# A change to a kernel

A Trainium2 kernel in raw Bass. Each change is traced through the code before it is run; then its result is given, and at the end why.

## The inputs

From the reference program:

~~~python
kernel_name = 'mk_gnn_resnorm_d2_gnn_r8_8e4340'
~~~

The reference program's inputs, by name, type and shape:

~~~text
x: float32 [6250, 256]
src: int32 [106250]
dst: int32 [106250]
edge_attr_256: float32 [106250, 256]
L0_gnn_W1: float32 [256, 256]
L0_gnn_b1: float32 [256]
L0_gnn_W2: float32 [256, 256]
L0_gnn_b2: float32 [256]
L0_gnn_bn1_gamma: float32 [256]
L0_gnn_bn1_beta: float32 [256]
L0_gnn_bn1_mean: float32 [256]
L0_gnn_bn1_var: float32 [256]
L0_gnn_bn2_gamma: float32 [256]
L0_gnn_bn2_beta: float32 [256]
L0_gnn_bn2_mean: float32 [256]
L0_gnn_bn2_var: float32 [256]
L1_gnn_W1m: float32 [256, 256]
L1_gnn_b1m: float32 [256]
L1_gnn_W2m: float32 [256, 256]
L1_gnn_b2m: float32 [256]
L1_gnn_W1u: float32 [256, 512]
L1_gnn_b1u: float32 [512]
L1_gnn_W2u: float32 [512, 256]
L1_gnn_b2u: float32 [256]
L1_gnn_gamma: float32 [256]
L1_gnn_beta: float32 [256]
~~~

## The kernel

This version passes the check below. Parts that the changes do not touch are left out, as marked.

~~~python
from collections import namedtuple
from contextlib import ExitStack
import numpy as np
import concourse.bass as bass
from concourse import mybir
ALU = mybir.AluOpType
ACT = mybir.ActivationFunctionType
AX_X = mybir.AxisListType.X
F32 = mybir.dt.float32
F32R = mybir.dt.float32r
I32 = mybir.dt.int32
P = 128
D = 256
KD = D // P
TILES = 8
PAIRS = TILES // 2
GROUP = TILES * P
WIN = 80
CHUNK = 242
BLK = 2
ROUND = 16
PER_ROUND = ROUND // PAIRS
ERING = 8
AHEAD = 3
# ... lines 25 to 27 left out
RSQRT_GUESS = 1597463007.0
VT = ["L0_b1", "L0_b2", "bn1_gamma", "bn1_beta", "bn1_mean", "bn1_var",
# ... lines 30 to 50 stand in the diff
    g0=(None, -16, -7, 0, 4), v1=(None, -13, -4, 4, 11), g=(None, -14, -6, 0, 8), w0=(None, -12, -1, 5, 11),
    w1=(None, -11, -1, NO, NO), r=(None, -11, -2, 1, 5), dev0=(None, -7, NO, NO, NO), dev1=(None, -6, NO, NO, NO),
    t=(-16, -6, 0, 1, 5), s=(-14, -5, 0, 3, 6), ss=(-12, -4, 0, 3, 8), nb=(NO, -1, 1, NO, NO), o=(-7, 0, 0, NO, NO),
    rows=(NO, NO, NO, 14, 18), out=(-8, -3, 8, 13, 19))
LAST_SUMS = 7
# ... lines 56 to 62 stand in the diff
    for i in range(first):
        for s in range(ROUND):
# ... lines 65 to 77 left out
def known(n):
    return isinstance(n, int)
def build(nc, x, xT, src, dst, edge, edgeT, w1T, w2T, w1m, w2mT, w1u, w2u, vt, vr, out):
    N = x.shape[0]
    E = edge.shape[0]
    full = E // GROUP
    G = -(-E // GROUP)
    M = G * PAIRS
# ... lines 86 to 88 left out
    R = N // CHUNK
    ROUNDS = R + 1
    left = N - R * CHUNK
    C = R + 2
# ... lines 93 to 97 left out
    chunks = [(c * CHUNK, CHUNK) for c in range(R)] + [(R * CHUNK, left - ENDING), (N - ENDING, ENDING)]
# ... lines 99 to 110 left out
    def due_a(stage, i, s):
        return due(stage, A_AT, STAGES_A, LAST_A, i, s)
# ... lines 113 to 117 left out
    def ending(c):
        return known(c) and c >= R
    def apart_b(c):
        return known(c) and c >= R - 1
    def rows_of(c):
        return (span(c)[1], 1) if ending(c) else (span(c)[1] // BLK, BLK)
    def span(c):
        return chunks[c] if known(c) else (c * CHUNK, CHUNK)
    def nodes(c):
        n0, w = span(c)
# ... lines 128 to 130 left out
    def degrees_last(c):
        return known(c) and c == R - 1
    def later(c):
        return not known(c) or 0 < c < R
# ... lines 135 to 137 left out
    z_dram = nc.dram_tensor("z_scratch", [G, P, AHEAD * D], F32, kind="Internal").ap()
    with ExitStack() as ctx:
        def sb(name, shape, dt=F32):
            return ctx.enter_context(nc.sbuf_tensor(name, shape, dt))
        def sem(name):
            return ctx.enter_context(nc.semaphore(name))
        def sems(name, n):
            return [sem(f"{name}{i}") for i in range(n)]
        bank = [ctx.enter_context(nc.psum_tensor(f"bank{i}", [P, 512], F32)) for i in range(8)]
# ... lines 147 to 153 left out
        with ExitStack() as first:
            def sb_first(name, shape):
                return first.enter_context(nc.sbuf_tensor(name, shape, F32))
            ez_sb = [sb_first(f"ez{s}", [P, KD, AHEAD * P]) for s in range(2)]
            zc_sb = [sb_first(f"zc{s}", [P, AHEAD * D]) for s in range(2)]
            w1T_sb, w2T_sb = sb_first("w1T_sb", [P, KD, D]), sb_first("w2T_sb", [P, KD, D])
# ... lines 160 to 176 left out
        ones = sb("ones", [P, P])
        ident = sb("ident", [P, P])
        w1m_sb = sb("w1m_sb", [P, KD, D])
        w2u_sb = sb("w2u_sb", [P, KH, D])
        xt_x = w2u_sb[:, 0:KD, 0:left]
        wmu_sb = sb("wmu_sb", [P, KD, H2])
        bmu_hi, bmu_lo = (sb(n, [1, H2], F32R) for n in ("bmu_hi", "bmu_lo"))
        vt_sb = sb("vt_sb", [P, len(VT), KD])
# ... lines 185 to 190 stand in the diff
        nb_n = sb("nb_n", [P, BLK])
        small_n = Small(st_n, mv_n, ve_n, rs_n, nt_n, nb_n)
        some, some_x = sb("some", [1, CHUNK], F32R), sb("some_x", [1, left], F32R)
        small_x = [Small(sb(f"st_x{e}", [P, 1, 6]), sb(f"mv_x{e}", [P, 2, 2]), sb(f"ve_x{e}", [P, 2]),
                         sb(f"rs_x{e}", [P, 2]), sb(f"nt_x{e}", [P, 2]), sb(f"nb_x{e}", [P, 1])) for e in range(2)]
        node = sb("node", [P, 11, 2 * D])
        def by_feature(i, of=KD):
            half = node[:, i:i + of // KD, 0:KD * CHUNK]
# ... lines 199 to 209 stand in the diff
            return m_all[:, 6 * e + i, :, 0:chunks[R + e][1]]
        def message_rows(e, i, half):
            return m_all[:, 6 * e + i, half:half + 1, 0:D]
        def tiles_a(c):
            if not ending(c):
# ... lines 215 to 223 stand in the diff
        def tiles_b(c):
            if not ending(c):
                return last_b if apart_b(c) else nodes_b
            e = c - R
            n0 = chunks[c][0] - R * CHUNK
# ... lines 229 to 231 left out
        def small(c):
            return small_x[c - R] if ending(c) else small_n
# ... lines 234 to 241 left out
        def vec(name, k):
            return vt_sb[:, VT.index(name), k:k + 1]
        def row(name, rows, blocks):
            i = len(VR) if name == "b2u" else VR.index(name)
            return vr_sb[0:rows, i, :].unsqueeze(1).broadcast_to([rows, blocks, D])
        win_in, vt_in, w1m_in, consts_in = map(sem, ("win_in", "vt_in", "w1m_in", "consts_in"))
        src_first, ends_in = sem("src_first"), sems("ends_in", 2)
        consts_made = sem("consts_made")
        tiny = sem("tiny")
        win_ready, win_spread, extent_ready, counted, general_made = map(
            sem, ("win_ready", "win_spread", "extent_ready", "counted", "general_made"))
        ends_ready, lists_turned, lists_made = map(sem, ("ends_ready", "lists_turned", "lists_made"))
        bn_made, acc_zero, w_fused, w_kept = map(sem, ("bn_made", "acc_zero", "w_fused", "w_kept"))
        e_in, m_in = sems("e_in", ERING), sems("m_in", ROUND)
        ez_in, z_out = sems("ez_in", 2), sems("z_out", 2)
        z_kept0, z_kept, z_put = map(sem, ("z_kept0", "z_kept", "z_put"))
        e_moved = sem("e_moved")
# ... lines 259 to 271 stand in the diff
        xa_x_in, xb_x_in, x_dev = sems("xa_x_in", 3), sems("xb_x_in", 3), sems("x_dev", 2)
        eps_added, rooted, x_x1, x_o = map(sem, ("eps_added", "rooted", "x_x1", "x_o"))
        def dev_a(c):
            return (x_dev[c - R], 0) if ending(c) else (a_dev, DEV_A * c)
# ... lines 276 to 287 left out
        def nodes_T(array, c):
            n0, w = chunks[c]
            return array.rearrange("(k p) n -> p k n", p=P)[:, :, n0:n0 + w]
        def node_rows(array, c):
            n0, w = chunks[c]
# ... lines 293 to 296 left out
        def z_bank(s):
            return bank[4 + s % ZBANKS]
        def e_bank(s):
# ... lines 300 to 305 stand in the diff
        def w_bank(c):
            return v_bank(c, 0)
# ... lines 308 to 321 left out
        def _(sp):
            sp.dma_start(src_0[:], src[0:2 * GROUP].rearrange("(g p u) -> p g u", p=P, u=TILES)).then_inc(src_first, 16)
            sp.dma_start(vt_sb[:], vt).then_inc(vt_in, 16)
            for n in range(ERING):
                sp.dma_start(e_sb[n], edge_rows(n)).then_inc(e_in[n], 16)
                if n == 1:
                    sp.dma_start(w1m_sb[:], w1m.rearrange("(k p) m -> p k m", p=P)).then_inc(w1m_in, 16)
                if n in (1, 5):
                    g = n // PAIRS
                    sp.dma_start(ez_sb[g][:], edge_columns(g, TILES - AHEAD, TILES)).then_inc(ez_in[g], 16)
# ... lines 332 to 335 left out
            sp.dma_start(vr_sb[:, 0:len(VR), :], vr.partition_broadcast(P)).then_inc(consts_in, 16)
            def load_again(n):
# ... lines 338 to 341 left out
                if j == 2:
                    sp.wait_ge(z_out[g % 2], 16 * (g // 2 + 1))
# ... lines 344 to 349 stand in the diff
                    sp.wait_ge(e_moved, n + 1)
                    sp.dma_start(e_sb[n % ERING], edge_rows(n + ERING)).then_inc(e_in[n % ERING], 16)
                if j == 0 and 1 <= g < G - 1:
# ... lines 353 to 362 stand in the diff
                    if j < 3:
                        sp.wait_ge(z_made, 3 * g + j + 1)
# ... lines 365 to 367 left out
            def node_a(i, s):
                if (i, s) == (0, ROUND - 1):
                    sp.dma_start(xt_x, xT.rearrange("(k p) n -> p k n", p=P)[:, :, R * CHUNK:N]).then_inc(xt_x_in, 16)
                for c in due_a("xt", i, s):
                    if c:
                        sp.wait_ge(a_h, c)
                        sp.wait_ge(a_xc, c)
                    else:
                        sp.wait_ge(lists_turned, 4)
                    sp.dma_start(xt_n[:], nodes_T(xT, c)).then_inc(xt_in, 16)
                for c in due_a("xab", i, s):
                    rows, t = rows_of(c)[0], tiles_a(c)
                    sp.wait_ge(a_xab, 2 * (c + 1))
                    sp.dma_start(node_rows(xa_dram, c), t.xa[0:rows, :, :]).then_inc(xab_out, 16)
# ... lines 382 to 385 left out
            def node_b(i, s):
# ... lines 387 to 397 left out
                for c in due_b("xb", i, s):
# ... lines 399 to 402 left out
                    sp.dma_start(t.xb[0:rows, :, :], node_rows(xb_dram, c)).then_inc(loaded, 16)
                for c in due_b("out", i, s):
# ... lines 405 to 408 left out
                    sp.dma_start(node_rows(out, c), tiles_b(c).o[0:rows_of(c)[0], :, :]).then_inc(o_out, 16)
# ... lines 410 to 413 left out
            def load_weights():
                sp.wait_ge(a_h, C)
                sp.wait_ge(a_xc, C)
                sp.dma_start(w2u_sb[:], w2u.rearrange("(k p) m -> p k m", p=P)).then_inc(w2u_in, 16)
# ... lines 418 to 425 stand in the diff
                load_weights()
                for n in range(M):
                    edges_second(n)
                for n in range(B_END + 1):
                    node_b(*divmod(n, ROUND))
            with sp.Else():
                for n in range(A_END + 1):
                    edges_first(n)
# ... lines 434 to 439 stand in the diff
                    node_b(*divmod(n, ROUND))
            sp.wait_ge(o_out, 16 * C)
        @block.gpsimd
        def _(pool):
# ... lines 444 to 453 left out
            pool.memset(ident[:], 0.0).then_inc(consts_made, 1)
# ... lines 455 to 500 left out
        def _(act):
# ... lines 502 to 517 left out
            def keep_weights():
                act.wait_ge(w_fused, 1)
                for k in range(KD):
                    act.copy(wmu_sb[:, k, :], bank[2 + k][:]).then_inc(w_kept, 1)
            def keep_bias():
                act.wait_ge(w_fused, 2)
                act.copy(bmu_hi[:], bank[2][0:1, :]).then_inc(w_kept, 1)
            def node_a(i, s):
                for c in due_a("xc", i, s):
                    w, t = span(c)[1], tiles_a(c)
                    if ending(c):
                        act.wait_ge(xt_x_in, 16)
                        act.wait_ge(pair_summed, M - ROUND + (2 if c == R else 2 * PAIRS))
                    else:
                        act.wait_ge(xt_in, 16 * c + 16)
                    if later(c):
                        act.wait_ge(a_u, c)
# ... lines 535 to 549 stand in the diff
                    if later(c):
# ... lines 551 to 583 stand in the diff
                for half, (stage, made, done) in enumerate((("g0", b_v0, b_g0), ("g", b_v, b_g))):
                    for c in due_b(stage, i, s):
                        w, t = span(c)[1], tiles_b(c)
                        act.wait_ge(made, c + 1)
                        if later(c):
# ... lines 589 to 593 left out
                for c in due_b("o", i, s):
# ... lines 595 to 598 left out
                    for b in range(blocks):
                        act_scale = m.rs[0:rows, blocks + b:blocks + b + 1]
                        last = act.activation(t.o[0:rows, b, :], t.s[0:rows, b, :], ACT.Identity,
                                              bias=m.nb[0:rows, b:b + 1], scale=act_scale)
                    last.then_inc(b_o, 1)
            def move_edges(i, s):
# ... lines 605 to 607 left out
                act.copy(e_bank(s)[:], e_all[:, s % ERING, :]).then_inc(e_moved, 1)
            def relu(i, s):
                act.wait_ge(added, ROUND * i + s + 1)
# ... lines 611 to 617 stand in the diff
            def keep_third(i, q):
                g = PER_ROUND * i + q
                act.wait_ge(pair_summed, PAIRS * g + (2 if known(g) and g == G - 1 else PAIRS))
                act.copy(zc_sb[q % 2][:, 2 * D:3 * D], ahead_bank[1][:, 0:D]).then_inc(z_kept, 1)
            def put_z(i, s, taken):
# ... lines 623 to 628 left out
                act.copy(z_bank(s)[:, lo:2 * D], e_all[:, s % ERING, lo:2 * D]).then_inc(z_put, 1)
            def gelu(i, s):
                act.wait_ge(added, M + ROUND * i + s + 1)
                if s % PAIRS == 3 and not (known(i) and ROUND * i + s < ZBANKS):
                    act.wait_ge(pair_summed, M + ROUND * i + s - ZBANKS + 1)
# ... lines 634 to 636 left out
            def copy_sums(first, i, q):
                h = PER_ROUND * i + q
                act.wait_ge(pair_summed, first + PAIRS * h + PAIRS)
                act.copy(sum_n[q % 2][:], bank[q % 2][0:WIN, 0:D + 1]).then_inc(sum_copied, 1)
            def first_pass(i, s):
# ... lines 642 to 649 left out
                if known(i) and i * ROUND + s == M - 2:
                    act.wait_ge(z_out[q % 2], 32 * i + 16 * (q // 2))
                    keep_third(i, q)
                before = (i, q - 1) if q else (i - 1, PER_ROUND - 1)
                if j == 0 and (not known(i) or 0 <= PER_ROUND * before[0] + before[1] < G):
# ... lines 655 to 662 stand in the diff
                    if s == 11:
                        keep_bias()
                node_a(i, s)
            def second_pass(i, s):
                q, j = divmod(s, PAIRS)
# ... lines 668 to 673 left out
                before = (i, q - 2) if q >= 2 else (i - 1, q - 2 + PER_ROUND)
# ... lines 675 to 705 left out
        def _(pe):
# ... lines 707 to 724 left out
            def fuse_weights():
# ... lines 726 to 730 left out
                last.then_inc(w_fused, 1)
            def fuse_bias():
                pe.wait_ge(vt_in, 16)
                pe.wait_ge(w_kept, KD)
                for k in range(KD):
# ... lines 736 to 741 stand in the diff
                        last = pe.matmul(psum[:, i * CHUNK:i * CHUNK + w], weights[:, k, i * P:(i + 1) * P],
                                         values[:, k, 0:w], start=(k == 0), stop=(k == KD - 1))
# ... lines 744 to 760 stand in the diff
                for c in due_a("uT", i, s):
                    rows, blocks = rows_of(c)
                    pe.wait_ge(a_u, c + 1)
                    if ending(c):
                        if c == R:
                            pe.wait_ge(added, M)
# ... lines 767 to 797 stand in the diff
                for half, (stage, made) in enumerate((("v0", b_v0), ("v1", b_v))):
                    for c in due_b(stage, i, s):
                        w, t = span(c)[1], tiles_b(c)
                        if half and not ending(c):
# ... lines 802 to 814 left out
                for b in range(BLK):
                    for c in due_b(("w0", "w1")[b], i, s):
                        rows, blocks = rows_of(c)
# ... lines 818 to 838 left out
            def sum_all_windows(h, q):
                pe.sem_inc(gen_go, 1)
                with pe.Fori(0, NW) as k:
# ... lines 842 to 848 left out
                    turn_sums(bank[0], sum_n[0], True).then_inc(gen_turned, 1)
                pe.wait_ge(gen_seg, (h + 1) * NW)
                pe.sem_inc(pair_summed, PAIRS)
            def ahead(i, q, a):
                if a == 0:
                    pe.wait_ge(ez_in[q % 2], ez_used(i, q))
# ... lines 855 to 863 stand in the diff
                pe.wait_ge(act_made, ROUND * i + s + 1)
                if j % 2 == 0:
                    pe.wait_ge(sel_made, 2 * g + j // 2 + 1)
                if j == 0:
                    if not (known(g) and g < 2):
                        pe.wait_ge(acc_done, g - 1)
# ... lines 870 to 872 left out
            def turn_group(first, i, q):
                h = first + PER_ROUND * i + q
                pe.wait_ge(sum_copied, h + 1)
                if first:
                    pe.wait_ge(acc_done, h)
                    pe.wait_ge(iota_put, 1)
# ... lines 879 to 889 left out
            def sums_split(i, s):
# ... lines 891 to 895 left out
                if j == 0:
                    if known(h) and h < G + 2:
                        pe.wait_ge(acc_done, G)
# ... lines 899 to 906 left out
                if j == 3:
                    last.then_inc(pair_summed, PAIRS)
            def first_pass(i, s):
# ... lines 910 to 916 stand in the diff
                    if j == 1 and (not known(i) or PER_ROUND * i + q > 0):
                        last = turn_group(0, *before)
                    if j % 2:
                        last.then_inc(pair_summed, 2)
                if known(i) and i * ROUND + s == M:
                    turn_group(0, *before).then_inc(sum_turned, 1)
                if known(i) and i == 0:
                    if s == 6:
# ... lines 925 to 931 stand in the diff
                if not known(i) or 0 <= ROUND * earlier[0] + earlier[1] < M:
# ... lines 933 to 935 left out
                before = (i, 0) if q == 3 else (i - 1, q + 1)
# ... lines 937 to 946 left out
            def products_general(i, q):
                for j in range(3):
                    product(i, PAIRS * q + j, gen_added)
# ... lines 950 to 957 stand in the diff
                pe.wait_ge(win_ready, 1)
# ... lines 959 to 964 stand in the diff
                groups(pe, products_general, 1, ROUNDS)
# ... lines 966 to 971 left out
        def _(dve):
# ... lines 973 to 980 left out
            def apart():
                dve.sem_inc(waited, 1)
# ... lines 983 to 1044 left out
            dve.tensor_scalar(general[:], bank[4][:, 0:1], 1.0, None, ALU.min).then_inc(general_made, 1)
# ... lines 1046 to 1053 left out
            is_general = dve.value_load(general[0:1, 0:1], min_val=0, max_val=1)
            def keep_rest():
# ... lines 1056 to 1061 stand in the diff
            def selection(rel, first, i, q, pair):
                h = first + PER_ROUND * i + q
                if not pair and not (known(h) and h < 2):
                    dve.wait_ge(pair_summed, PAIRS * h - PAIRS)
# ... lines 1066 to 1070 left out
            def selection_apart(i, q, half):
                h = G + PER_ROUND * i + q
                if not half:
                    dve.wait_ge(pair_summed, PAIRS * h - PAIRS)
                    if known(h):
                        dve.wait_ge(iota_put, 1)
                g = PER_ROUND * i + q
                t0, t1 = 4 * half, 4 * half + 4
                select(q % 2, rel_u[:, t0:t1, g:g + 1] if known(g) else rel_u[:, t0:t1, bass.ds(g, 1)], t0, t1,
                       bank[2][:, 0:WIN]).then_inc(sel_made, 1)
# ... lines 1081 to 1157 left out
            def clear(c, inverse):
                degree = acc[:, KD, nodes(c)]
                dve.scalar_tensor_tensor(out=degree, in0=degree, scalar=1.0, in1=inverse, op0=ALU.min, op1=ALU.mult)
                dve.tensor_copy(acc[:, 0:KD, nodes(c)], zero[:].unsqueeze(2).broadcast_to([P, KD, span(c)[1]])
                                ).then_inc(a_clear, 1)
            def node_a(i, s):
                for c in due_a("h", i, s):
                    w, t = span(c)[1], tiles_a(c)
                    if ending(c):
                        dve.wait_ge(xt_x_in, 16)
                    else:
# ... lines 1169 to 1176 stand in the diff
                    last.then_inc(a_h, 1)
# ... lines 1178 to 1184 stand in the diff
                for c in due_a("d1", i, s):
                    w, u, (dev, n) = span(c)[1], tiles_a(c).u, dev_a(c)
                    n += 2 if degrees_last(c) else 0
# ... lines 1188 to 1208 stand in the diff
                    dve.wait_ge(a_uT, c + 1)
                    if later(c):
                        dve.wait_ge(a_x1, c)
                    sums_T = node_bank(c, 1)
                    done = n + 1 if ending(c) or degrees_last(c) else n + 4
                    for k, step in enumerate(statistics(small(c), lambda b: sums_T[0:rows, b * D:(b + 1) * D], rows, blocks)):
                        chain(step, dev, done + k)
                for stage, first in (("dev0", True), ("dev1", False)):
                    for c in due_a(stage, i, s):
                        (rows, blocks), (dev, n) = rows_of(c), dev_a(c)
                        if degrees_last(c):
                            dve.wait_ge(rooted, 1)
# ... lines 1221 to 1223 left out
                        if not first:
                            negative_mean(small(c), rows, slice(0, blocks)).then_inc(a_rs, 1)
                for c in due_a("x1", i, s):
                    if ending(c):
                        rows, m = rows_of(c)[0], small(c)
                        dve.wait_ge(rooted, c - R + 2)
                        dve.wait_ge(pair_summed, M)
# ... lines 1231 to 1256 stand in the diff
                    chain(dve.tensor_scalar(degrees[:, 0, :], acc[:, KD, nodes(c)], 1.0, None, ALU.max), dev, n + 3)
                    chain(dve.reciprocal(degrees[:, 1, :], degrees[:, 0, :]), dev, n + 4)
                    clear(c, degrees[:, 1, :])
            def node_b(i, s):
                for c in due_b("q", i, s):
# ... lines 1262 to 1264 left out
                    dve.wait_ge(acc_done, G + groups_needed(c))
# ... lines 1266 to 1273 left out
                for c in due_b("nb", i, s):
                    rows, blocks = rows_of(c)
# ... lines 1276 to 1349 left out
            def first_pass(i, s):
# ... lines 1351 to 1356 left out
                    add_edges(i, s)
                before = (i, q - 1) if q else (i - 1, PER_ROUND - 1)
# ... lines 1359 to 1370 stand in the diff
                selects = j < 2 and known(i) and by_sbuf(i, q)
                if selects:
# ... lines 1373 to 1380 left out
                if known(i) and i == 0 and s == 2:
                    dve.tensor_copy(bank[2][:, 0:WIN], iota[:]).then_inc(iota_put, 1)
                before = (i, 0) if q == 3 else (i - 1, q + 1)
# ... lines 1384 to 1390 left out
            def node_tiles_left():
                dve.wait_ge(a_clear, C)
# ... lines 1393 to 1404 stand in the diff
                groups(dve, second_pass_general, 1, ROUNDS)
                rounds(dve, node_b, *LOOP_B, B_END)
# ... lines 1407 to 1435 left out
~~~

## The check

Each version is built for the chip and then run in the instruction-level simulator with its race detector on. The run must end, and the outputs must be finite and agree with the reference within bounds. A version can fail by a data race, a semaphore race, a deadlock, NaN or inf, wrong values, a read of memory that it has not written, or a refusal by the build. The simulator fills memory that was never written with NaN and refuses most reads of bytes that still belong to an earlier tile.

## Change 1, to the kernel above

~~~diff
--- before.py
+++ after.py
@@ -30,21 +30,21 @@
       "bn2_gamma", "bn2_beta", "bn2_mean", "bn2_var", "b2m", "b2u", "b1u_lo", "b1u_hi"]
 VR = ["b1m", "gamma", "beta"]
 A_AT, B_AT = 24, 30
-STAGES_A = dict(xt=-10, xc=0, h=0, f=1, z1=2, d0=1, d1=2, d2=3, g=4, z2=5, t=7, u=8, uT=9, st=11, dev0=12, dev1=13,
-                x1=14, x1T=15, xa=15, xb=16, x1Ts=17, xab=18, y0=18, y1=18, yr=20, y=22)
+STAGES_A = dict(xt=-10, xc=0, h=0, hx=1, z1=1, d0=1, d1=2, d2=3, g=3, z2=4, u=7, uT=8, y0=8, y1=9, st=10, dev0=11, dev1=12,
+                x1=13, yr=14, xa=15, xb=16, y=16, xab=18)
 STAGES_B = dict(xa=0, xb=8, over=-1, q=0, v0=3, g0=4, v1=7, g=8, w0=11, w1=12, r=13, dev0=16, dev1=17, t=20, s=21, ss=24,
                 o=33, out=35)
 DEV_A, DEV_B = 17, 17
 ENDING = 80
 NO = -10 ** 6
 LAST_A = dict(
-    xc=(None, None, -10, -8, -5), h=(None, None, -10, -2, 0), f=(None, None, -10, -2, 1), z1=(None, None, -9, -1, 2),
+    xc=(None, None, -10, -8, -5), h=(None, None, -10, -1, 0), hx=(None, None, -9, -1, 1), z1=(None, None, -9, -1, 1),
     d0=(None, None, 15, NO, NO), d1=(None, None, 15, NO, NO), d2=(None, None, 15, NO, NO),
-    g=(None, None, -8, 0, 2), z2=(None, None, -7, 1, 4), t=(None, None, -5, 1, 4), u=(None, None, -5, 1, 4),
-    uT=(None, None, -5, 3, 5), st=(None, -14, -4, 3, 6), dev0=(None, -13, NO, NO, NO), dev1=(None, -12, -1, NO, NO),
-    x1=(None, -12, -1, 4, 8), x1T=(None, -11, 0, 5, 7), x1Ts=(None, -10, 1, 5, 7), y0=(None, -9, 2, 6, 8),
-    y1=(None, -9, 4, NO, NO), yr=(None, -8, 7, 9, 11), xa=(None, -10, 12, 13, 14), xb=(None, -9, 12, 13, 14),
-    degrees=(NO, NO, NO, 15, 16), xab=(None, -6, 12, 13, 14), y=(None, -4, 7, 9, 11))
+    g=(None, None, -8, 0, 2), z2=(None, None, -7, 0, 2), u=(None, None, -5, 1, 3),
+    uT=(None, None, -5, 1, 3), y0=(None, None, -4, 3, 3), y1=(None, None, -3, NO, NO),
+    st=(None, None, -4, 2, 4), dev0=(None, None, NO, NO, NO), dev1=(None, None, -1, NO, NO),
+    x1=(None, -12, 1, 7, 8), yr=(None, None, 3, 5, 6), xa=(None, -10, 12, 13, 14), xb=(None, -9, 12, 13, 14),
+    degrees=(NO, NO, NO, 15, 16), xab=(None, -6, 12, 13, 14), y=(None, -7, 3, 5, 6))
 LAST_B = dict(
     over=(None, None, -10, NO, NO),
     xa=(None, None, -9, 7, 1), xb=(None, -9, -16, -3, 1), q=(None, None, -9, -2, 0), v0=(None, -16, -6, 0, 7),
@@ -56,7 +56,7 @@
 COPIES = (None, -16, -14, -11, -6, -4, -1)
 TURNS = (-16, -14, -12, -8, -3, 0, 5)
 ADDITIONS = (-16, -14, -12, -9, -3, -2, 0)
-Tiles_a = namedtuple("Tiles_a", "xt h xc f g u x1 x1T y xa xb")
+Tiles_a = namedtuple("Tiles_a", "xt h xc g u x1 y xa xb")
 Tiles_b = namedtuple("Tiles_b", "q g2 r s o xa xb some")
 Small = namedtuple("Small", "st mv ve rs nt nb")
 def rounds(eng, body, first, stop, last):
@@ -185,6 +185,7 @@
         vr_sb = sb("vr_sb", [P, len(VR) + 1, D])
         bn_v, bn_r, bn_t2 = (sb(n, [P, 2 * KD]) for n in ("bn_v", "bn_r", "bn_t2"))
         bn_s, bn_c, bn_t = (sb(n, [P, 2, KD]) for n in ("bn_s", "bn_c", "bn_t"))
+        b1_f = sb("b1_f", [P, KD])
         st_n = sb("st_n", [P, BLK, 6])
         mv_n = sb("mv_n", [P, 2 * BLK, 2])
         ve_n, rs_n, nt_n = (sb(n, [P, 2 * BLK]) for n in ("ve_n", "rs_n", "nt_n"))
@@ -199,11 +200,12 @@
             return half.rearrange("p a (k n) -> p a k n", n=CHUNK)
         def by_node(i):
             return node[:, i, :].rearrange("p (b d) -> p b d", d=D)
-        xt_n, h_n, xc_n, f_n, g_n, u_n = (by_feature(i)[:, 0] for i in range(6))
-        x1_n, x1T_n, y_n, xa_n, xb_n = by_node(6), by_feature(7)[:, 0], by_node(8), by_node(9), by_node(10)
+        xt_n, h_n, xc_n, g_n, u_n = (by_feature(i)[:, 0] for i in (0, 1, 2, 4, 5))
+        y_n, xa_n, xb_n = by_node(8), by_node(9), by_node(10)
         q_n, g2_n, r_n, s_n, o_n = by_feature(0)[:, 0], by_feature(1, KH), by_node(3), by_node(4), by_node(5)
         xa_l, xb_l = by_node(9), by_node(10)
-        nodes_a = Tiles_a(xt_n, h_n, xc_n, f_n, g_n, u_n, x1_n, x1T_n, y_n, xa_n, xb_n)
+        nodes_a = Tiles_a(xt_n, h_n, xc_n, g_n, u_n, None, y_n, xa_n, xb_n)
+        w1c_sb = node[:, 7, :].rearrange("p (k m) -> p k m", k=KD)
         nodes_b = Tiles_b(q_n, g2_n, r_n, s_n, o_n, xa_l, xb_l, some)
         last_b = Tiles_b(q_n, g2_n, r_n, by_node(6), by_node(6), by_node(7), by_node(8), some)
         def message_slot(e, i):
@@ -215,9 +217,9 @@
                 return nodes_a
             e = c - R
             n0 = chunks[c][0] - R * CHUNK
-            h, xc, f, u = (message_slot(e, i) for i in range(4))
+            h, xc, g, u = (message_slot(e, i) for i in range(4))
             x1, xa, xb = (m_all[:, i, e:e + 1, 0:D] for i in (12, 13, 14))
-            return Tiles_a(xt_x[:, :, n0:n0 + chunks[c][1]], h, xc, f, f, u, x1, xc, message_rows(e, 4, 1), xa, xb)
+            return Tiles_a(xt_x[:, :, n0:n0 + chunks[c][1]], h, xc, g, u, x1, message_rows(e, 4, 1), xa, xb)
         def degree_rows(c):
             n0 = chunks[c][0] - R * CHUNK
             return m_all[:, 15, :, n0:n0 + chunks[c][1]]
@@ -259,13 +261,13 @@
         added, act_made, act_high, act_low, z_made = map(sem, ("added", "act_made", "act_high", "act_low", "z_made"))
         sel_made, pair_summed, sum_copied, sum_turned, acc_done = map(
             sem, ("sel_made", "pair_summed", "sum_copied", "sum_turned", "acc_done"))
-        waited, iota_put = sem("waited"), sem("iota_put")
+        waited, iota_put, last_ahead = sem("waited"), sem("iota_put"), sem("last_ahead")
         gen_go, gen_added, gen_rel, gen_sel, gen_seg, gen_copied, gen_turned, gen_acc = map(
             sem, ("gen_go", "gen_added", "gen_rel", "gen_sel", "gen_seg", "gen_copied", "gen_turned", "gen_acc"))
-        (xt_in, a_h, a_xc, a_f, a_z1, a_g, a_z2, a_t, a_u, a_uT, a_rs, a_x1, a_x1T, a_x1Ts, a_xab, a_y, a_yr, a_clear,
+        (xt_in, a_h, a_xc, a_hx, a_z1, a_g, a_z2, a_u, a_uT, a_rs, a_x1, a_xab, a_y, a_yr, a_clear,
          a_dev, xab_out, y_out) = map(sem, (
-            "xt_in", "a_h", "a_xc", "a_f", "a_z1", "a_g", "a_z2", "a_t", "a_u", "a_uT", "a_rs", "a_x1", "a_x1T",
-            "a_x1Ts", "a_xab", "a_y", "a_yr", "a_clear", "a_dev", "xab_out", "y_out"))
+            "xt_in", "a_h", "a_xc", "a_hx", "a_z1", "a_g", "a_z2", "a_u", "a_uT", "a_rs", "a_x1",
+            "a_xab", "a_y", "a_yr", "a_clear", "a_dev", "xab_out", "y_out"))
         (xa_in, xb_in, b_over, b_q, b_v0, b_v, b_g0, b_g, b_w, b_r, b_s, b_nb, b_o, b_dev, o_out) = map(sem, (
             "xa_in", "xb_in", "b_over", "b_q", "b_v0", "b_v", "b_g0", "b_g", "b_w", "b_r", "b_s", "b_nb", "b_o", "b_dev", "o_out"))
         xt_x_in, w2u_in = sem("xt_x_in"), sem("w2u_in")
@@ -300,6 +302,8 @@
             return bank[4 + s % 2]
         ahead_bank = bank[6:8]
         def node_bank(c, i):
+            if known(c) and c == R + 1 and not i:
+                return bank[(G - 2) % 2]
             return bank[(4 + 2 * (c - R) if ending(c) else 2) + i]
         def v_bank(c, half):
             return bank[4 + 2 * (c - R) + half if ending(c) else 3]
@@ -344,6 +348,10 @@
                     sp.dma_start(e_all[:, slot, D:2 * D], z_dram[g, :, 0:D]).then_inc(e_in[slot], 16)
                 if j == 3:
                     sp.dma_start(e_all[:, slot, :], z_dram[g, :, D:3 * D]).then_inc(e_in[slot], 16)
+            def store_ahead(g):
+                sp.wait_ge(z_kept0, g + 1)
+                sp.wait_ge(z_kept, g + 1)
+                sp.dma_start(z_dram[g], zc_sb[g % 2][:]).then_inc(z_out[g % 2], 16)
             def edges_first(n):
                 g, j = divmod(n, PAIRS)
                 if n + ERING < M:
@@ -353,10 +361,8 @@
                     sp.wait_ge(pair_summed, PAIRS * g)
                     sp.dma_start(ez_sb[(g + 1) % 2][:], edge_columns(g + 1, TILES - AHEAD, TILES)
                                  ).then_inc(ez_in[(g + 1) % 2], 16)
-                if j == 3 and 1 <= g <= G:
-                    sp.wait_ge(z_kept0, g)
-                    sp.wait_ge(z_kept, g)
-                    sp.dma_start(z_dram[g - 1], zc_sb[(g - 1) % 2][:]).then_inc(z_out[(g - 1) % 2], 16)
+                if j == 3 and 1 <= g < G:
+                    store_ahead(g - 1)
             def edges_second(n):
                 g, j = divmod(n, PAIRS)
                 if n + ERING < M:
@@ -418,8 +424,9 @@
             sp.wait_ge(general_made, 1)
             is_general = sp.value_load(general[0:1, 0:1], min_val=0, max_val=1)
             with sp.If(is_general > 0):
-                for n in range(PAIRS * (G + 1)):
+                for n in range(M):
                     edges_first(n)
+                store_ahead(G - 1)
                 for n in range(A_END + 1):
                     node_a(*divmod(n, ROUND))
                 prefill()
@@ -434,6 +441,8 @@
                     if n == M:
                         prefill()
                     node_a(*divmod(n, ROUND))
+                    if n == M + 7:
+                        store_ahead(G - 1)
                 load_weights()
                 for n in range(B_END + 1):
                     edges_second(n)
@@ -535,15 +544,6 @@
                     for k in range(KD):
                         last = act.activation(t.xc[:, k, 0:w], t.xt[:, k, 0:w], ACT.Identity, bias=bn_c[:, 1, k:k + 1])
                     last.then_inc(a_xc, 1)
-                for c in due_a("f", i, s):
-                    w, t = span(c)[1], tiles_a(c)
-                    act.wait_ge(a_h, c + 1)
-                    if later(c):
-                        act.wait_ge(a_z1, c)
-                    for k in range(KD):
-                        last = act.activation(t.f[:, k, 0:w], t.h[:, k, 0:w], ACT.Identity,
-                                              bias=bn_c[:, 0, k:k + 1], scale=bn_s[:, 0, k:k + 1])
-                    last.then_inc(a_f, 1)
                 for c in due_a("g", i, s):
                     w, t = span(c)[1], tiles_a(c)
                     act.wait_ge(a_z1, c + 1)
@@ -551,33 +551,22 @@
                         act.wait_ge(a_z2, c)
                     for k in range(KD):
                         last = act.activation(t.g[:, k, 0:w], node_bank(c, 0)[:, k * CHUNK:k * CHUNK + w], ACT.Gelu,
-                                              bias=vec("L0_b1", k))
+                                              bias=b1_f[:, k:k + 1])
                     last.then_inc(a_g, 1)
                 for c in due_a("x1", i, s):
                     if ending(c):
                         continue
-                    (rows, blocks), t, m = rows_of(c), tiles_a(c), small(c)
+                    (rows, blocks), m = rows_of(c), small(c)
                     act.wait_ge(a_rs, c + 1)
-                    if later(c):
-                        act.wait_ge(a_x1T, c)
-                        act.wait_ge(a_xab, 2 * c)
                     for b in range(blocks):
-                        last = act.activation(t.x1[0:rows, b, :], node_bank(c, 1)[0:rows, b * D:(b + 1) * D], ACT.Identity,
-                                              bias=m.nb[0:rows, b:b + 1], scale=m.rs[0:rows, b:b + 1])
+                        x1 = node_bank(c, 1)[0:rows, b * D:(b + 1) * D]
+                        last = act.activation(x1, x1, ACT.Identity, bias=m.nb[0:rows, b:b + 1], scale=m.rs[0:rows, b:b + 1])
                     last.then_inc(a_x1, 1)
-                for c in due_a("x1Ts", i, s):
-                    w, t = span(c)[1], tiles_a(c)
-                    act.wait_ge(a_x1T, c + 1)
-                    if later(c):
-                        act.wait_ge(a_y, c)
-                    act.copy(t.x1T[:, :, 0:w],
-                             node_bank(c, 1)[:, 0:KD * CHUNK].rearrange("p (k n) -> p k n", n=CHUNK)[:, :, 0:w]
-                             ).then_inc(a_x1Ts, 1)
             def node_b(i, s):
                 for c in due_b("over", i, s):
                     if known(c) and c == 0:
                         act.wait_ge(a_clear, C)
-                        act.wait_ge(a_yr, C)
+                        act.wait_ge(a_xab, 2 * C)
                     else:
                         act.wait_ge(b_r, c)
                     act.copy(v_bank(c, 0)[:, 0:span(c)[1]], acc[:, KD, nodes(c)]).then_inc(b_over, 1)
@@ -611,7 +600,10 @@
                 act.activation(m_sb[s], m_sb[s], ACT.Relu).then_inc(act_made, 1)
             def keep_two(i, q):
                 g = PER_ROUND * i + q
-                act.wait_ge(pair_summed, PAIRS * g + (PAIRS if known(g) and g == G - 1 else 2))
+                if known(g) and g == G - 1:
+                    act.wait_ge(last_ahead, 1)
+                else:
+                    act.wait_ge(pair_summed, PAIRS * g + 2)
                 if not (known(i) and PER_ROUND * i + q < 2):
                     act.wait_ge(z_out[q % 2], 32 * i + 16 * (q // 2))
                 act.copy(zc_sb[q % 2][:, 0:2 * D], ahead_bank[0][:]).then_inc(z_kept0, 1)
@@ -655,8 +647,8 @@
                     if not (known(i) and i * ROUND + s == M):
                         keep_third(*before)
                     copy_sums(0, *before)
-                    if known(i) and i * ROUND + s == M:
-                        keep_two(*before)
+                if known(i) and i * ROUND + s == M + 4:
+                    keep_two(*divmod(G - 1, PER_ROUND))
                 if known(i) and i == 0:
                     if s == 8:
                         keep_weights()
@@ -736,6 +728,16 @@
                     pe.matmul(bank[2][0:1, :], vec("b2m", k), w1u_sb[:, k, :], start=(k == 0), stop=(k == KD - 1))
                 pe.matmul(bank[3][:, 0:D], ones[0:1, :], b2u_row[:].rearrange("a k p -> a (k p)"), start=True, stop=True
                           ).then_inc(w_fused, 1)
+            def fuse_norms():
+                pe.wait_ge(w_kept, KD + 3)
+                pe.wait_ge(bn_made, 1)
+                for k in range(KD):
+                    pe.matmul(bank[2][:, 0:D], ones[:], w1m_sb[:, k, :], start=(k == 0), stop=(k == KD - 1))
+                for m in range(KD):
+                    for k in range(KD):
+                        last = pe.matmul(bank[2][:, D + m:D + m + 1], w1T_sb[:, k, m * P:(m + 1) * P], bn_c[:, 0, k:k + 1],
+                                         start=(k == 0), stop=(k == KD - 1))
+                last.then_inc(w_fused, 1)
             def dense(psum, weights, values, w):
                 for i in range(KD):
                     for k in range(KD):
@@ -744,17 +746,17 @@
                 return last
             def node_a(i, s):
                 for c in due_a("z1", i, s):
-                    pe.wait_ge(a_f, c + 1)
+                    pe.wait_ge(a_h, c + 1)
                     if ending(c):
                         if c == R:
                             pe.wait_ge(added, M - 1)
                         else:
-                            pe.wait_ge(z_kept0, G)
+                            pe.wait_ge(acc_done, G - 1)
                     elif later(c):
-                        pe.wait_ge(a_t, c)
+                        pe.wait_ge(a_yr, c)
                     else:
-                        pe.wait_ge(w_kept, KD + 3)
-                    dense(node_bank(c, 0), w1T_sb, tiles_a(c).f, span(c)[1]).then_inc(a_z1, 1)
+                        pe.wait_ge(w_kept, KD + 4)
+                    dense(node_bank(c, 0), w1T_sb, tiles_a(c).h, span(c)[1]).then_inc(a_z1, 1)
                 for c in due_a("z2", i, s):
                     pe.wait_ge(a_g, c + 1)
                     dense(node_bank(c, 0), w2T_sb, tiles_a(c).g, span(c)[1]).then_inc(a_z2, 1)
@@ -767,31 +769,19 @@
                         else:
                             pe.wait_ge(z_kept, G)
                     if later(c):
-                        pe.wait_ge(a_yr, c)
+                        pe.wait_ge(a_xab, 2 * c)
                     for b in range(blocks):
                         for k in range(KD):
                             last = pe.transpose(node_bank(c, 1)[0:rows, b * D + k * P:b * D + (k + 1) * P],
                                                 tiles_a(c).u[:, k, b * rows:(b + 1) * rows], ident[:])
                     last.then_inc(a_uT, 1)
-                for c in due_a("x1T", i, s):
-                    rows, blocks = rows_of(c)
-                    if ending(c):
-                        pe.wait_ge(x_x1, c - R + 1)
-                    else:
-                        pe.wait_ge(a_x1, c + 1)
-                    for b in range(blocks):
-                        for k in range(KD):
-                            last = pe.transpose(node_bank(c, 1)[:, k * CHUNK + b * rows:k * CHUNK + (b + 1) * rows],
-                                                tiles_a(c).x1[0:rows, b, k * P:(k + 1) * P], ident[0:rows, 0:rows])
-                    last.then_inc(a_x1T, 1)
                 for b in range(BLK):
                     for c in due_a(("y0", "y1")[b], i, s):
                         rows, blocks = rows_of(c)
-                        pe.wait_ge(a_x1Ts, c + 1)
                         for k in range(KD):
-                            last = pe.matmul(node_bank(c, 1)[0:rows, b * D:(b + 1) * D],
-                                             tiles_a(c).x1T[:, k, b * rows:(b + 1) * rows],
-                                             w1m_sb[:, k, :], start=(k == 0), stop=(k == KD - 1))
+                            last = pe.matmul(node_bank(c, 0)[0:rows, b * D:(b + 1) * D],
+                                             tiles_a(c).u[:, k, b * rows:(b + 1) * rows],
+                                             w1c_sb[:, k, :], start=(k == 0), stop=(k == KD - 1))
                         if b == blocks - 1:
                             last.then_inc(a_y, 1)
             def node_b(i, s):
@@ -855,9 +845,10 @@
                 if a != 1 and not (known(i) and PER_ROUND * i + q < 1):
                     pe.wait_ge(z_kept if a else z_kept0, PER_ROUND * i + q)
                 for k in range(KD):
-                    pe.matmul(ahead_bank[a // 2][:, a % 2 * D:(a % 2 + 1) * D],
-                              ez_sb[q % 2][:, k, a * P:(a + 1) * P],
-                              w1m_sb[:, k, :], start=(k == 0), stop=(k == KD - 1))
+                    last = pe.matmul(ahead_bank[a // 2][:, a % 2 * D:(a % 2 + 1) * D],
+                                     ez_sb[q % 2][:, k, a * P:(a + 1) * P],
+                                     w1m_sb[:, k, :], start=(k == 0), stop=(k == KD - 1))
+                return last
             def sums(i, s):
                 q, j = divmod(s, PAIRS)
                 g = PER_ROUND * i + q
@@ -910,7 +901,7 @@
                 q, j = divmod(s, PAIRS)
                 before = (i, q - 1) if q else (i - 1, PER_ROUND - 1)
                 if not known(i) or i * ROUND + s < M:
-                    a = (0, 2, 1, None)[j] if known(i) and PER_ROUND * i + q == G - 1 else (0, 1, None, 2)[j]
+                    a = (0, 2, None, None)[j] if known(i) and PER_ROUND * i + q == G - 1 else (0, 1, None, 2)[j]
                     if a is not None:
                         ahead(i, q, a)
                     last = sums(i, s)
@@ -925,7 +916,11 @@
                         fuse_weights()
                     if s == 9:
                         fuse_bias()
+                    if s == 14:
+                        fuse_norms()
                 node_a(i, s)
+                if known(i) and i * ROUND + s == M + 4:
+                    ahead(*divmod(G - 1, PER_ROUND), 1).then_inc(last_ahead, 1)
             def second_pass(i, s):
                 q, j = divmod(s, PAIRS)
                 earlier = (i, s - 4) if s >= 4 else (i - 1, s - 4 + ROUND)
@@ -950,8 +945,8 @@
                 pe.wait_ge(act_made, M + ROUND * i + PAIRS * (q + 1))
                 sum_all_windows(G + PER_ROUND * i + q, q)
             def banks_left():
-                pe.wait_ge(a_t, C)
                 pe.wait_ge(a_yr, C)
+                pe.wait_ge(x_x1, 2)
                 pe.wait_ge(z_kept0, G)
                 pe.wait_ge(z_kept, G)
             with pe.If(is_general > 0):
@@ -959,6 +954,7 @@
                 pe.matmul(bank[0][:, 0:G], ones[0:1, :], win_f[:], start=True, stop=True).then_inc(win_spread, 1)
                 fuse_weights()
                 fuse_bias()
+                fuse_norms()
                 groups(pe, sums_general, 1, ROUNDS)
                 rounds(pe, node_a, *LOOP_A, A_END)
                 banks_left()
@@ -1056,6 +1052,15 @@
                 dve.wait_ge(w_kept, KD + 1)
                 dve.tensor_tensor(bmu_lo[:], bank[2][0:1, :], bmu_hi[:].bitcast(F32), ALU.subtract).then_inc(w_kept, 1)
                 dve.tensor_copy(vr_sb[:, len(VR), :], bank[3][:, 0:D]).then_inc(w_kept, 1)
+            def keep_norms():
+                dve.wait_ge(w_fused, 3)
+                dve.tensor_tensor(b1_f[:], bank[2][:, D:D + KD], v["L0_b1"], ALU.add)
+                for k in range(KD):
+                    dve.scalar_tensor_tensor(out=w1c_sb[:, k, :], in0=bank[2][:, 0:D], scalar=-1.0 / D, in1=w1m_sb[:, k, :],
+                                             op0=ALU.mult, op1=ALU.add)
+                for k in range(KD):
+                    last = dve.tensor_scalar(w1T_sb[:, k, :], w1T_sb[:, k, :], bn_s[:, 0, k:k + 1], None, ALU.mult)
+                last.then_inc(w_kept, 1)
             def select(s, positions, t0, t1, numbers=iota):
                 return dve.tensor_tensor(sel[s][:, t0:t1, 0:WIN], numbers[:].unsqueeze(1).broadcast_to([P, t1 - t0, WIN]),
                                          positions.broadcast_to([P, t1 - t0, WIN]), ALU.is_equal)
@@ -1169,8 +1174,7 @@
                         dve.wait_ge(xt_in, 16 * c + 16)
                     dve.wait_ge(acc_done, groups_needed(c))
                     if later(c):
-                        dve.wait_ge(a_f, c)
-                        dve.wait_ge(a_u, c)
+                        dve.wait_ge(a_z1, c)
                     for k in range(KD):
                         last = dve.scalar_tensor_tensor(out=t.h[:, k, 0:w], in0=t.xt[:, k, 0:w], scalar=2.0,
                                                         in1=acc[:, k, nodes(c)], op0=ALU.mult, op1=ALU.add)
@@ -1178,7 +1182,7 @@
                 for c in due_a("d0", i, s):
                     w, u, (dev, n) = span(c)[1], tiles_a(c).u, dev_a(c)
                     if later(c):
-                        dve.wait_ge(a_uT, c + 1 if degrees_last(c) else c)
+                        dve.wait_ge(a_y, c + 1 if degrees_last(c) else c)
                     n += 2 if degrees_last(c) else 0
                     chain(dve.tensor_scalar(u[:, 0, 0:w], acc[:, KD, nodes(c)], 1.0, None, ALU.max), dev, n + 1)
                     chain(dve.reciprocal(u[:, 1, 0:w // 2], u[:, 0, 0:w // 2]), dev, n + 2)
@@ -1188,21 +1192,24 @@
                     chain(dve.reciprocal(u[:, 1, w // 2:w], u[:, 0, w // 2:w]), dev, n + 3)
                 for c in due_a("d2", i, s):
                     clear(c, tiles_a(c).u[:, 1, 0:span(c)[1]])
-                for c in due_a("t", i, s):
-                    w, h = span(c)[1], tiles_a(c).h
-                    dve.wait_ge(a_z2, c + 1)
+                for c in due_a("hx", i, s):
+                    w, t = span(c)[1], tiles_a(c)
+                    dve.wait_ge(a_h, c + 1)
                     dve.wait_ge(a_xc, c + 1)
-                    dve.tensor_tensor(h[:, :, 0:w],
-                                      node_bank(c, 0)[:, 0:KD * CHUNK].rearrange("p (k n) -> p k n", n=CHUNK)[:, :, 0:w],
-                                      h[:, :, 0:w], ALU.add).then_inc(a_t, 1)
+                    for k in range(KD):
+                        last = dve.scalar_tensor_tensor(out=t.xc[:, k, 0:w], in0=t.h[:, k, 0:w], scalar=bn_s[:, 1, k:k + 1],
+                                                        in1=t.xc[:, k, 0:w], op0=ALU.mult, op1=ALU.add)
+                    last.then_inc(a_hx, 1)
                 for c in due_a("u", i, s):
                     w, t = span(c)[1], tiles_a(c)
-                    dve.wait_ge(a_t, c + 1)
+                    dve.wait_ge(a_z2, c + 1)
+                    dve.wait_ge(a_hx, c + 1)
                     if not ending(c) and not degrees_last(c):
                         dve.wait_ge(a_clear, c + 1)
                     for k in range(KD):
-                        last = dve.scalar_tensor_tensor(out=t.u[:, k, 0:w], in0=t.h[:, k, 0:w], scalar=bn_s[:, 1, k:k + 1],
-                                                        in1=t.xc[:, k, 0:w], op0=ALU.mult, op1=ALU.add)
+                        last = dve.scalar_tensor_tensor(out=t.u[:, k, 0:w], in0=node_bank(c, 0)[:, k * CHUNK:k * CHUNK + w],
+                                                        scalar=bn_s[:, 1, k:k + 1], in1=t.xc[:, k, 0:w],
+                                                        op0=ALU.mult, op1=ALU.add)
                     last.then_inc(a_u, 1)
                 for c in due_a("st", i, s):
                     (rows, blocks), (dev, n) = rows_of(c), dev_a(c)
@@ -1231,26 +1238,31 @@
                         dve.tensor_scalar(tiles_a(c).x1[0:rows, 0, :], node_bank(c, 1)[0:rows, 0:D], m.mv[0:rows, 0, 0:1],
                                           m.rs[0:rows, 0:1], ALU.subtract, ALU.mult).then_inc(x_x1, 1)
                 for c in due_a("yr", i, s):
-                    rows, blocks = rows_of(c)
+                    (rows, blocks), m = rows_of(c), small(c)
                     dve.wait_ge(a_y, c + 1)
+                    if ending(c):
+                        dve.wait_ge(rooted, c - R + 2)
                     if later(c):
                         dve.wait_ge(y_out, 16 * c)
-                    dve.tensor_tensor(tiles_a(c).y[0:rows, :, :],
-                                      node_bank(c, 1)[0:rows, 0:blocks * D].rearrange("p (b d) -> p b d", d=D),
-                                      row("b1m", rows, blocks), ALU.add).then_inc(a_yr, 1)
+                    for b in range(blocks):
+                        last = dve.scalar_tensor_tensor(out=tiles_a(c).y[0:rows, b, :],
+                                                        in0=node_bank(c, 0)[0:rows, b * D:(b + 1) * D],
+                                                        scalar=m.rs[0:rows, b:b + 1], in1=vr_sb[0:rows, VR.index("b1m"), :],
+                                                        op0=ALU.mult, op1=ALU.add)
+                    last.then_inc(a_yr, 1)
                 for stage, name in (("xa", "b2u"), ("xb", "beta")):
                     for c in due_a(stage, i, s):
                         (rows, blocks), t = rows_of(c), tiles_a(c)
                         if ending(c):
                             dve.wait_ge(x_x1, c - R + 1)
+                            x1 = t.x1[0:rows, :, :]
                         else:
                             dve.wait_ge(a_x1, c + 1)
+                            x1 = node_bank(c, 1)[0:rows, 0:blocks * D].rearrange("p (b d) -> p b d", d=D)
                         if later(c):
                             dve.wait_ge(xab_out, 32 * c)
-                        to = t.xa if name == "b2u" else t.xb
-                        for b in range(blocks):
-                            last = dve.tensor_tensor(to[0:rows, b:b + 1, :], t.x1[0:rows, b:b + 1, :], row(name, rows, 1), ALU.add)
-                        last.then_inc(a_xab, 1)
+                        dve.tensor_tensor((t.xa if name == "b2u" else t.xb)[0:rows, :, :], x1, row(name, rows, blocks), ALU.add
+                                          ).then_inc(a_xab, 1)
                 for c in due_a("degrees", i, s):
                     degrees, (dev, n) = degree_rows(c), dev_a(c)
                     dve.wait_ge(pair_summed, M)
@@ -1359,12 +1371,14 @@
                 if j == 3 and (not known(i) or 0 <= PER_ROUND * before[0] + before[1] < G - PER_ROUND):
                     accumulate_group(0, *before, KD + 1)
                 if known(i) and G - PER_ROUND <= PER_ROUND * before[0] + before[1] < G:
-                    if j == (0 if PER_ROUND * before[0] + before[1] == G - 1 else 2):
+                    if j == {G - 1: 0, G - 2: 3}.get(PER_ROUND * before[0] + before[1], 2):
                         accumulate_group(0, *before, KD + 1)
                 if selects:
                     selection(rel_p, 0, *after, 2 * j - 3)
                 if known(i) and i == 0 and s == 13:
                     keep_rest()
+                if known(i) and i == 1 and s == 1:
+                    keep_norms()
                 node_a(i, s)
             def second_pass(i, s):
                 q, j = divmod(s, PAIRS)
@@ -1393,12 +1407,14 @@
                 dve.wait_ge(a_xc, C)
                 dve.wait_ge(a_z1, C)
                 dve.wait_ge(a_z2, C)
-                dve.wait_ge(a_uT, C)
+                dve.wait_ge(a_y, C)
+                dve.wait_ge(z_out[(G - 1) % 2], 16 * (G // 2))
             dve.wait_ge(acc_zero, 2)
             with dve.If(is_general > 0):
                 dve.wait_ge(win_spread, 1)
                 link(dve.tensor_copy(win_bc[:], bank[0][:, 0:G]))
                 keep_rest()
+                keep_norms()
                 groups(dve, first_pass_general, 1, ROUNDS)
                 rounds(dve, node_a, *LOOP_A, A_END)
                 node_tiles_left()
~~~

### Trace

Step 1. Hunks in order.
- Stages: `f`, `t`, `x1T`, `x1Ts` go, `hx` comes, the rest is re-timed; `Tiles_a` loses three fields.
- New `b1_f`; `w1c_sb` takes node slot 7; ending `g` takes the old `f` message slot; `x1` stays in PSUM for ordinary chunks.
- New semaphores `last_ahead` and `a_hx`; `node_bank(R+1, 0)` becomes `bank[(G - 2) % 2]`.
- SP: `store_ahead`; the last store is issued at M+7.
- ACT: `f` and `x1Ts` removed, `x1` in place in PSUM, `over` waits `a_xab`, last `keep_two` at M+4.
- PE: `fuse_norms`, z1 from `h`, y from `u` into bank 0 of the pair, last `ahead` at M+4, `banks_left` altered.
- DVE: `keep_norms`, `hx`, new `u`, `yr`, `xa`/`xb`; group G-2 is accumulated at j == 3; new `z_out` wait.

Step 2. Algebra of the folds. z1 was W1ᵀ(s·h + c) + b1. `fuse_norms` multiplies the unscaled `w1T_sb` by `bn_c[:, 0, k:k + 1]`, and `keep_norms` adds `L0_b1` to it. Only after `dve.wait_ge(w_fused, 3)` is `w1T_sb` scaled by `bn_s[:, 0, k]`, per input partition. For y, `ones` times `w1m_sb`, summed over k, gives column sums on every partition. So `w1c = w1m - colsum/D`, and u·w1c = (u - mean)·w1m. `yr` multiplies by `rs` and adds b1m, which equals x1·w1m + b1m. For u, the old s·(z2+h)+xc becomes s·z2 + (s·h + xc). All three are equal in real arithmetic.

Step 3. Counts on `w_kept` and `w_fused`. ACT adds 2 for the weights and 1 for the bias, `keep_rest` adds 2, so 5 = KD+3 is everything before `fuse_norms`. `keep_norms` adds the sixth, and z1(0) waits KD+4. PE increments `w_fused` three times. No wait can be met by a different set. Bank 2 is rewritten only after `keep_rest` and `keep_bias` have counted. The groups in it run one after another, so a later start clears bits and keeps data, as the Trainium skill's PSUM page states. Each new DVE instruction has at most one PSUM tensor input.
The wait for the `w1T_sb` load and the definition of `v` are in lines left out.

Step 4. Does z1(0) deadlock on `keep_norms` at step 17? PE issues `fuse_norms` at step 14 and DVE runs `keep_rest` at 13. `A_AT` is 24 and symbolic rounds repeat every 16 steps, so z1(0) is about step 25. DVE reaches 17 first.

Step 5. Ordinary chunks, with base 0 and the neighbour 16 steps away.
- z1(c) at 1 waits `a_yr` c, done at -2.
- h(c) at 0 waits `a_z1` c.
- hx reads h and xc after `a_h` and `a_xc`, and writes xc. u waits `a_hx`. The next xc waits `a_u`.
- g waits `a_z2` of the previous chunk.
- d0(c) overwrites u after `a_y` c, issued at -7.
- uT(c) at 8 waits `a_xab` 2c; xb of c-1 was at 0.
Each reuse has its wait. h is also read by hx, but DVE waits `a_hx` in u before the next h write.

Step 6. Does y overwrite PSUM still being read? y has no `a_u` wait of its own, but uT is placed before it on PE with `pe.wait_ge(a_u, c + 1)`, in the same step for chunk c at 8 and also for R+1 at 3. For R, uT is at 1 and y at 3. u has finished reading bank 4 by then. y0 and y1 are disjoint columns in sequence.

Step 7. x1 in place. ACT waits `a_rs`, which follows the statistics reads of bank 3. DVE then waits `a_x1`, and PE rewrites after `a_xab`. PSUM reading and fp32 writing are both legal for ACT. No two engines hold bank 3 together.

Step 8. End of the schedule. The message slots line up when M = 16(R+1), so R-2 has base M-24. y1(R-2) is at -15 and yr(R-2) at -10, ahead of z1(R-1) at -9. xb(R-2) at -9 precedes uT(R-1) at -5. For R-1, `d0` moved late, so its u stage lacks that wait; but z1(R-1) waited for `a_yr` R-1, which covers y(R-2).
For R: h and hx at -1 in code order, z1 at -1 after `added` M-1, so bank 4's last edge M-2 has been read. z2 and g at 0, u and uT at 1, st at 2, y at 3, yr at 5. For R+1: h 0, z1 and hx 1, g and z2 2, u, uT and y 3, st 4, yr 6. No wait looks to a later step. The step at which `rooted` is produced is left out; the new `rooted` waits in yr give the ordering.

Step 9. Is bank (G-2)%2 free for z1(R+1)? G = 4(R+1), so it is bank 0. Group G-2 is turned at M-3 and accumulated at M-1, and `acc_done` G-1 is exactly that. Group G-1 uses bank 1. Later use needs `a_yr` C in `banks_left`; its call on the ordinary branch is left out.

Step 10. Ending slots: g(R) takes slot 2, though xc(R) waits only for slots 0 and 1. g waits `a_z1`, and z1(R) stands on PE behind all sums to M-1, since matmuls complete in order. Slot 8 for R+1 is likewise covered.

Step 11. Last ahead product. `ahead(..., 1)` at PE M+4 increments `last_ahead`; ACT at M+4 waits 1, copies bank 6, and raises `z_kept0` to G. R+1 no longer uses bank 6, so nothing overwrites columns 0:D. uT(R+1) in bank 7 waits `z_kept` G, met by `keep_third` at M-2. `keep_two` needs `z_out` 32R+16, which is 2R+1 odd stores, and exactly 2R+1 are issued before G-1. SP stores at M+7, and DVE waits 16·(G/2), the full count. In the general branch `groups(..., 1, ROUNDS)` seems to leave g symbolic for the last group, so the `last_ahead` wait would not be built; ACT's general body is left out.

Step 12. Dropping `a_yr` from `over`: it writes bank 3, now released by `a_xab` 2C. The ending y uses banks 4 and 0, and `banks_left` holds PE for `a_yr` C. The `x_x1` 2 wait replaces the removed x1T ordering on banks 5 and 7. `w1c_sb` in slot 7 is reloaded as `last_b.xa` only late in the B phase, after every y; that SP wait is left out.

Step 13. Weighing. No printed line gives a failure. The riskiest new access is z1(R+1) in bank 0, closed by `pe.wait_ge(acc_done, G - 1)`; next is the late bank 6 read, closed by `last_ahead`. The remaining risk lies in unseen waits, chiefly over reused `first` memory and the `w1T_sb` load. The forecast is a pass.

Verdict before the run: it passes the check (chance of passing: 77 in 100).

### Result

The version passed the check. It also gave the right result on a Trainium2 chip.

## Why change 1 passed

A near version failed with a data race:

~~~text
RaceCondition: Single-core race (core 0)
WRITE(m_lo0) without proper synchronization with prior op READ(zc1) that updates z_out1 to 832, but this WRITE only waited on z_out1 >= 816. The prior op is SDMA packets on HWDGE queue of SP (qSPDynamicHW) engines 0,1,2,3,4,5,6,7,8,9,10,11,12,13,14,15 (#743 on engine 0).
Prior Instruction I-4467 :  SP DMACopy wait:S[z_kept]>=104 out=[dt.float32@z_scratch_set+10125312:[[768, 128], [1, 768]]] in=[dt.float32@zc1_set:[[768, 128], [1, 768]]] queue=qSPDynamicHW mode=Copy oob_is_err=True cce_op=AluOpType.bypass single_packet=False ant_dge_precooked=True  update:S[z_out1]+=16
[cut]
~~~

From that version to this one:

~~~diff
--- before.py
+++ after.py
@@ -1409,4 +1409,5 @@
                 dve.wait_ge(a_z2, C)
                 dve.wait_ge(a_y, C)
+                dve.wait_ge(z_out[(G - 1) % 2], 16 * (G // 2))
             dve.wait_ge(acc_zero, 2)
             with dve.If(is_general > 0):
~~~

The last store, `sp.dma_start(z_dram[g], zc_sb[g % 2][:])`, is now issued only after step `n == M + 7`. `zc_sb` lives in the `first` stack, whose space later tiles reuse.

The message gives `z_kept>=104`, so G is 104 and the last group, 103, reads `zc1`. Its store raises `z_out1` to 16·52 = 832. In the near version the write to `m_lo0` was not ordered behind a wait for that count. The writer of `m_lo0` had seen only 816, which is 51 stores. That matches `keep_two`'s wait `32 * i + 16 * (q // 2)` at group 103: 32·25 + 16. So the write to `m_lo0` could overwrite bytes of `zc1` while the DMA was still reading them.

The added `dve.wait_ge(z_out[(G - 1) % 2], 16 * (G // 2))` asks for exactly 832 in `node_tiles_left`. The message cuts off the writing instruction; it is likely one that follows that function.

The deciding rule, from the Trainium skill's DMA page, is that a transfer is known to have finished once its full completion count has arrived. That SP issued it, or that an earlier store finished, shows nothing.

In the kernel before the change the store came at `j == 3` of group G, step M+3. What ordered its read against the reuse is not in the printed lines.

The trace in hindsight. The forecast was right. Step 11 decided it: 2R+1 odd-slot stores precede the last one, and DVE waits 16·(G/2), the full count. With G = 104 this gives 51 stores, 816, and then 832, as the message shows.

One statement is false, without bearing on the forecast: step 1 says that `Tiles_a` loses three fields, but it loses two, `f` and `x1T`. Step 11 did not say which memory that wait guards, and step 13 named bank 0 and bank 6 as the riskiest and left `first` memory as an unseen risk, though the wait is printed.

Steps 3, 8, 9, 11 and 12 rested partly on left-out lines: the `w1T_sb` load, the making of `rooted`, the `banks_left` call, ACT's general body, and the SP wait before slot 7. The pass settles these for the path that was run; whether the general branch ran is not shown.

To carry over. When a change delays the last DMA that reads a buffer whose space is later reused, check that the first writer of the reused bytes is ordered after that DMA's completion, not just after the count of the store before it.
